# Scan phase: state ring widened to five slots, and the second channel half of the SSM output accumulated into DRAM by DMA, state by state

A Trainium2 kernel in raw Bass, reviewed for correctness before it was run.

## The reference

~~~python
import numpy as np
import jax
import jax.numpy as jnp
def _softmax(x, axis=-1):
    return jax.nn.softmax(x, axis=axis)
def _gelu(x):
    return jax.nn.gelu(x, approximate=True)
def _silu(x):
    return jax.nn.silu(x)
def _sigmoid(x):
    return jax.nn.sigmoid(x)
def _layernorm(x, axis=-1, eps=1e-05):
    m = jnp.mean(x, axis=axis, keepdims=True)
    v = jnp.var(x, axis=axis, keepdims=True)
    return (x - m) / jnp.sqrt(v + eps)
def _scatter_add(tgt, idx, src, axis=0):
    return tgt.at[idx].add(src)
def _segment_sum(src, seg, n):
    return jax.ops.segment_sum(src, seg, n)
kernel_name = 'mk_decoder_postln_d1_seqx_r4_af7456'
def setup_inputs(seed: int=0):
    np.random.seed(seed)
    _w = jnp.asarray
    def _rec_inputs():
        import jax
        import jax.numpy as jnp
        _rk = jax.random.key(seed)
        x = 2.818e-05 + 1 * jax.random.normal(jax.random.fold_in(_rk, 1), (4, 512, 512), jnp.float32)
        _lenS = 512 - jax.random.randint(jax.random.fold_in(_rk, 7), (4,), 0, max(1, 512 // 4) + 1, jnp.int32)
        _lenS2 = 512 - jax.random.randint(jax.random.fold_in(_rk, 8), (4,), 0, max(1, 512 // 4) + 1, jnp.int32)
        _ctx_1024P = jax.random.normal(jax.random.fold_in(_rk, 11), (4, 16, 256), jnp.float32)
        _ctx_1024c = jax.random.dirichlet(jax.random.fold_in(_rk, 511), 0.3 * jnp.ones((16,), jnp.float32), (4, 512))
        _ctx_1024t = jnp.einsum('bsk,bkd->bsd', _ctx_1024c, _ctx_1024P)
        _ctx_1024t = _ctx_1024t * jax.lax.rsqrt(jnp.mean(jnp.square(_ctx_1024t)) + 1e-12) * 0.953939
        ctx_1024 = 7.22013e-05 + 1.00017 * (_ctx_1024t + 0.3 * jax.random.normal(jax.random.fold_in(_rk, 611), (4, 512, 256), jnp.float32))
        return (x, ctx_1024)
    x, ctx_1024 = _rec_inputs()
    def _L0_attn_setup():
        import jax, jax.numpy as jnp
        import numpy as np
        import math
        H = 16
        KV = 8
        D = 128
        HID = 512
        LAYER_IDX = 1
        LAMBDA_INIT = 0.8 - 0.6 * math.exp(-0.3 * LAYER_IDX)
        EPS = 1e-05
        key = jax.random.key(seed)
        ks = jax.random.split(key, 8)
        B, S = (2, 512)
        op_size = H * D + 2 * KV * D
        return {'hidden_states': jax.random.normal(ks[0], (B, S, HID), jnp.float32), 'Wqkv_w': jax.random.normal(ks[1], (op_size, HID), jnp.float32) * 0.02, 'Wqkv_b': jnp.zeros((op_size,), jnp.float32), 'lambda_q1': jax.random.normal(ks[2], (D,), jnp.float32) * 0.1, 'lambda_k1': jax.random.normal(ks[3], (D,), jnp.float32) * 0.1, 'lambda_q2': jax.random.normal(ks[4], (D,), jnp.float32) * 0.1, 'lambda_k2': jax.random.normal(ks[5], (D,), jnp.float32) * 0.1, 'subln_w': jnp.ones((2 * D,), jnp.float32), 'out_w': jax.random.normal(ks[6], (HID, H * D), jnp.float32) * 0.02, 'out_b': jnp.zeros((HID,), jnp.float32)}
    _L0_attn_all = _L0_attn_setup()
    _L0_attn_in = {k: v for k, v in _L0_attn_all.items() if k in ('Wqkv_w', 'Wqkv_b', 'lambda_q1', 'lambda_k1', 'lambda_q2', 'lambda_k2', 'subln_w', 'out_w', 'out_b')}
    del _L0_attn_all
    def _L0_xattn_setup():
        import jax, jax.numpy as jnp
        import numpy as np
        B_, L_, D_MODEL = (4, 512, 256)
        D_STATE, D_CONV, EXPAND = (16, 4, 2)
        D_INNER = EXPAND * D_MODEL
        DT_RANK = (D_MODEL + 15) // 16
        def silu(x):
            return x * jax.nn.sigmoid(x)
        key = jax.random.key(seed)
        ks = jax.random.split(key, 10)
        f32 = jnp.float32
        hidden_states = jax.random.normal(ks[0], (B_, L_, D_MODEL), dtype=f32)
        z = jax.random.normal(ks[1], (B_, D_INNER, L_), dtype=f32)
        in_proj_w = jax.random.normal(ks[2], (D_INNER, D_MODEL), dtype=f32) * 0.02
        conv_w = jax.random.normal(ks[3], (D_INNER, 1, D_CONV), dtype=f32) * 0.1
        conv_b = jax.random.normal(ks[4], (D_INNER,), dtype=f32) * 0.02
        x_proj_w = jax.random.normal(ks[5], (DT_RANK + 2 * D_STATE, D_INNER), dtype=f32) * 0.02
        dt_proj_w = jax.random.uniform(ks[6], (D_INNER, DT_RANK), dtype=f32, minval=-DT_RANK ** (-0.5), maxval=DT_RANK ** (-0.5))
        dt = jnp.exp(jax.random.uniform(ks[7], (D_INNER,), dtype=f32, minval=np.log(0.001), maxval=np.log(0.1)))
        dt_proj_b = jnp.log(jnp.expm1(dt))
        A_log = jnp.log(jnp.broadcast_to(jnp.arange(1, D_STATE + 1, dtype=f32), (D_INNER, D_STATE)))
        D = jnp.ones((D_INNER,), f32)
        return {'hidden_states': hidden_states, 'z': z, 'in_proj_w': in_proj_w, 'conv_w': conv_w, 'conv_b': conv_b, 'x_proj_w': x_proj_w, 'dt_proj_w': dt_proj_w, 'dt_proj_b': dt_proj_b, 'A_log': A_log, 'D': D}
    _L0_xattn_all = _L0_xattn_setup()
    _L0_xattn_in = {k: v for k, v in _L0_xattn_all.items() if k in ('in_proj_w', 'conv_w', 'conv_b', 'x_proj_w', 'dt_proj_w', 'dt_proj_b', 'A_log', 'D')}
    del _L0_xattn_all
    def _L0_ffn_setup():
        import jax, jax.numpy as jnp
        import numpy as np
        B, S, EMB = (4, 512, 512)
        LAT, HID = (128, 256)
        E, K = (16, 8)
        SCALE = 2.5
        def _w(key, shape, fan_in):
            return jax.random.normal(key, shape, jnp.float32) * fan_in ** (-0.5)
        def _sqrelu(x):
            return jnp.square(jax.nn.relu(x))
        key = jax.random.key(seed)
        ks = jax.random.split(key, 11)
        return {'x': jax.random.normal(ks[0], (B, S, EMB), jnp.float32), 'sw1': _w(ks[1], (HID, EMB), EMB), 'swg': _w(ks[2], (HID, EMB), EMB), 'sw2': _w(ks[3], (EMB, HID), HID), 'rw1': _w(ks[4], (E, HID, LAT), LAT), 'rwg': _w(ks[5], (E, HID, LAT), LAT), 'rw2': _w(ks[6], (E, LAT, HID), HID), 'Wg': _w(ks[7], (E, EMB), EMB), 'Wdown': _w(ks[8], (LAT, EMB), EMB), 'Wup': _w(ks[9], (EMB, LAT), LAT), 'biases': jnp.zeros((E,), jnp.float32)}
    _L0_ffn_all = _L0_ffn_setup()
    _L0_ffn_in = {k: v for k, v in _L0_ffn_all.items() if k in ('sw1', 'swg', 'sw2', 'rw1', 'rwg', 'rw2', 'Wg', 'Wdown', 'Wup', 'biases')}
    del _L0_ffn_all
    return {'x': x, 'ctx_1024': ctx_1024, 'L0_attn_Wqkv_w': _L0_attn_in['Wqkv_w'], 'L0_attn_Wqkv_b': _L0_attn_in['Wqkv_b'], 'L0_attn_lambda_q1': _L0_attn_in['lambda_q1'], 'L0_attn_lambda_k1': _L0_attn_in['lambda_k1'], 'L0_attn_lambda_q2': _L0_attn_in['lambda_q2'], 'L0_attn_lambda_k2': _L0_attn_in['lambda_k2'], 'L0_attn_subln_w': _L0_attn_in['subln_w'], 'L0_attn_out_w': _L0_attn_in['out_w'], 'L0_attn_out_b': _L0_attn_in['out_b'], 'L0_xattn_in_proj_w': _L0_xattn_in['in_proj_w'], 'L0_xattn_conv_w': _L0_xattn_in['conv_w'], 'L0_xattn_conv_b': _L0_xattn_in['conv_b'], 'L0_xattn_x_proj_w': _L0_xattn_in['x_proj_w'], 'L0_xattn_dt_proj_w': _L0_xattn_in['dt_proj_w'], 'L0_xattn_dt_proj_b': _L0_xattn_in['dt_proj_b'], 'L0_xattn_A_log': _L0_xattn_in['A_log'], 'L0_xattn_D': _L0_xattn_in['D'], 'L0_ffn_sw1': _L0_ffn_in['sw1'], 'L0_ffn_swg': _L0_ffn_in['swg'], 'L0_ffn_sw2': _L0_ffn_in['sw2'], 'L0_ffn_rw1': _L0_ffn_in['rw1'], 'L0_ffn_rwg': _L0_ffn_in['rwg'], 'L0_ffn_rw2': _L0_ffn_in['rw2'], 'L0_ffn_Wg': _L0_ffn_in['Wg'], 'L0_ffn_Wdown': _L0_ffn_in['Wdown'], 'L0_ffn_Wup': _L0_ffn_in['Wup'], 'L0_ffn_biases': _L0_ffn_in['biases']}
def reference(x, ctx_1024, L0_attn_Wqkv_w, L0_attn_Wqkv_b, L0_attn_lambda_q1, L0_attn_lambda_k1, L0_attn_lambda_q2, L0_attn_lambda_k2, L0_attn_subln_w, L0_attn_out_w, L0_attn_out_b, L0_xattn_in_proj_w, L0_xattn_conv_w, L0_xattn_conv_b, L0_xattn_x_proj_w, L0_xattn_dt_proj_w, L0_xattn_dt_proj_b, L0_xattn_A_log, L0_xattn_D, L0_ffn_sw1, L0_ffn_swg, L0_ffn_sw2, L0_ffn_rw1, L0_ffn_rwg, L0_ffn_rw2, L0_ffn_Wg, L0_ffn_Wdown, L0_ffn_Wup, L0_ffn_biases):
    import jax
    import jax.numpy as jnp
    def _L0_attn_ref(hidden_states, Wqkv_w, Wqkv_b, lambda_q1, lambda_k1, lambda_q2, lambda_k2, subln_w, out_w, out_b):
        import jax, jax.numpy as jnp
        import numpy as np
        import math
        H = 16
        KV = 8
        D = 128
        HID = 512
        LAYER_IDX = 1
        LAMBDA_INIT = 0.8 - 0.6 * math.exp(-0.3 * LAYER_IDX)
        EPS = 1e-05
        B, S, _ = hidden_states.shape
        qkv = hidden_states @ Wqkv_w.T + Wqkv_b
        q, k, v = jnp.split(qkv, [H * D, H * D + KV * D], axis=-1)
        q = q.reshape(B, S, H // 2, 2, D)
        k = k.reshape(B, S, KV // 2, 2, D)
        v = v.reshape(B, S, KV // 2, 2 * D)
        rep = H // KV
        k = jnp.repeat(k, rep, axis=2)
        v = jnp.repeat(v, rep, axis=2)
        scale = D ** (-0.5)
        causal = jnp.tril(jnp.ones((S, S), bool))
        neg = jnp.finfo(jnp.float32).min
        def attn_map(qi, ki):
            s = jnp.einsum('bqhd,bkhd->bhqk', qi, ki) * scale
            s = jnp.where(causal, s, neg)
            return jax.nn.softmax(s, axis=-1)
        p1 = attn_map(q[:, :, :, 0], k[:, :, :, 0])
        p2 = attn_map(q[:, :, :, 1], k[:, :, :, 1])
        lam1 = jnp.exp(jnp.sum(lambda_q1 * lambda_k1))
        lam2 = jnp.exp(jnp.sum(lambda_q2 * lambda_k2))
        lam = lam1 - lam2 + LAMBDA_INIT
        p = p1 - lam * p2
        o = jnp.einsum('bhqk,bkhe->bqhe', p, v)
        rms = jax.lax.rsqrt(jnp.mean(o * o, axis=-1, keepdims=True) + EPS)
        o = o * rms * subln_w
        o = o * (1.0 - LAMBDA_INIT)
        o = o.reshape(B, S, H * D)
        return o @ out_w.T + out_b
    def _L0_xattn_ref(hidden_states, z, in_proj_w, conv_w, conv_b, x_proj_w, dt_proj_w, dt_proj_b, A_log, D):
        import jax, jax.numpy as jnp
        import numpy as np
        B_, L_, D_MODEL = (4, 512, 256)
        D_STATE, D_CONV, EXPAND = (16, 4, 2)
        D_INNER = EXPAND * D_MODEL
        DT_RANK = (D_MODEL + 15) // 16
        def silu(x):
            return x * jax.nn.sigmoid(x)
        Bsz, L, _ = hidden_states.shape
        d_inner, _, d_conv = conv_w.shape
        dt_rank = dt_proj_w.shape[1]
        d_state = A_log.shape[1]
        x = jnp.einsum('bld,ed->bel', hidden_states, in_proj_w)
        xc = jax.lax.conv_general_dilated(x, conv_w, window_strides=(1,), padding=[(d_conv - 1, 0)], feature_group_count=d_inner, dimension_numbers=('NCH', 'OIH', 'NCH'))
        x = silu(xc + conv_b[None, :, None])
        x_dbl = jnp.einsum('bdl,ed->bel', x, x_proj_w)
        dt_low, Bm, Cm = jnp.split(x_dbl, [dt_rank, dt_rank + d_state], axis=1)
        dt = jnp.einsum('brl,dr->bdl', dt_low, dt_proj_w)
        dt = jax.nn.softplus(dt + dt_proj_b[None, :, None])
        A = -jnp.exp(A_log)
        dt_t = jnp.moveaxis(dt, -1, 0)
        B_t = jnp.moveaxis(Bm, -1, 0)
        C_t = jnp.moveaxis(Cm, -1, 0)
        u_t = jnp.moveaxis(x, -1, 0)
        def step(state, inp):
            d, b, c, u = inp
            dA = jnp.exp(d[..., None] * A)
            state = state * dA + (d * u)[..., None] * b[:, None, :]
            y = jnp.einsum('bdn,bn->bd', state, c)
            return (state, y)
        state0 = jnp.zeros((Bsz, d_inner, d_state), x.dtype)
        _, ys = jax.lax.scan(step, state0, (dt_t, B_t, C_t, u_t))
        y = jnp.moveaxis(ys, 0, 2)
        y = y + D[None, :, None] * x
        y = y * silu(z)
        return jnp.swapaxes(y, 1, 2)
    def _L0_ffn_ref(x, sw1, swg, sw2, rw1, rwg, rw2, Wg, Wdown, Wup, biases):
        import jax, jax.numpy as jnp
        import numpy as np
        B, S, EMB = (4, 512, 512)
        LAT, HID = (128, 256)
        E, K = (16, 8)
        SCALE = 2.5
        def _w(key, shape, fan_in):
            return jax.random.normal(key, shape, jnp.float32) * fan_in ** (-0.5)
        def _sqrelu(x):
            return jnp.square(jax.nn.relu(x))
        b, s, d = x.shape
        x2 = x.reshape(-1, d)
        shared = x2 @ sw1.T * _sqrelu(x2 @ swg.T) @ sw2.T
        xl = x2 @ Wdown.T
        probas = jax.nn.sigmoid(x2 @ Wg.T)
        _, idx = jax.lax.top_k(probas + biases, K)
        p = jnp.take_along_axis(probas, idx, axis=-1)
        p = p / p.sum(-1, keepdims=True) * SCALE
        T = x2.shape[0]
        w_dense = jnp.zeros((T, E), x2.dtype).at[jnp.arange(T)[:, None], idx].add(p)
        acc = jnp.zeros_like(xl)
        for e in range(E):
            ye = xl @ rw1[e].T * _sqrelu(xl @ rwg[e].T) @ rw2[e].T
            acc = acc + w_dense[:, e:e + 1] * ye
        out = shared + acc @ Wup.T
        return out.reshape(b, s, d)
    x = _layernorm(x + _L0_attn_ref(x, L0_attn_Wqkv_w, L0_attn_Wqkv_b, L0_attn_lambda_q1, L0_attn_lambda_k1, L0_attn_lambda_q2, L0_attn_lambda_k2, L0_attn_subln_w, L0_attn_out_w, L0_attn_out_b), axis=-1)
    x = _layernorm(x + _L0_xattn_ref(ctx_1024, x, L0_xattn_in_proj_w, L0_xattn_conv_w, L0_xattn_conv_b, L0_xattn_x_proj_w, L0_xattn_dt_proj_w, L0_xattn_dt_proj_b, L0_xattn_A_log, L0_xattn_D), axis=-1)
    x = _layernorm(x + _L0_ffn_ref(x, L0_ffn_sw1, L0_ffn_swg, L0_ffn_sw2, L0_ffn_rw1, L0_ffn_rwg, L0_ffn_rw2, L0_ffn_Wg, L0_ffn_Wdown, L0_ffn_Wup, L0_ffn_biases), axis=-1)
    return x
_drawn_inputs = setup_inputs
def setup_inputs(seed=0):
    import zlib
    import numpy as np
    out = dict(_drawn_inputs(seed))
    spreads = {'L0_attn_Wqkv_b': (0.0, 0.1),
     'L0_attn_subln_w': (1.0, 0.2),
     'L0_attn_out_b': (0.0, 0.1),
     'L0_xattn_D': (1.0, 0.6),
     'L0_ffn_biases': (0.0, 0.1)}
    factors = {'L0_attn_lambda_q2': 3.225,
     'L0_xattn_x_proj_w': 8.0,
     'L0_xattn_dt_proj_w': 8.0,
     'L0_xattn_dt_proj_b': 8.0,
     'L0_xattn_A_log': 8.0}
    for name, (base, spread) in spreads.items():
        noise = np.random.default_rng([zlib.crc32(name.encode()), seed]).standard_normal(out[name].shape)
        drawn = base * np.exp(spread * noise) if base else spread * noise
        out[name] = jnp.asarray(drawn.astype(out[name].dtype))
    for name, factor in factors.items():
        out[name] = (out[name] * factor).astype(out[name].dtype)
    return out
~~~

## The kernel before

This version passed the check below.

Parts that the change does not touch are left out, as marked.

~~~python
import math
from contextlib import ExitStack
import concourse.bass as bass
from concourse import mybir
F32 = mybir.dt.float32
F32R = mybir.dt.float32r
BF16 = mybir.dt.bfloat16
ALU = mybir.AluOpType
ACT = mybir.ActivationFunctionType
AX = mybir.AxisListType
P = 128
B, T, HID = 4, 512, 512
KT = HID // P
TT = T // P
G = 4
HD = 128
E2 = 2 * HD
QC, KC, VC = 4 * HD, 2 * HD, E2
GC = QC + KC + VC
LAMBDA_INIT = 0.8 - 0.6 * math.exp(-0.3)
SCALE = HD ** -0.5
EPS = 1e-5
NEG = -1e30
CT = 4
NS = 16
RANK = 16
TAPS = 4
CTX = 256
NE = 16
LAT = 128
TOPK = 8
ROUTE_SCALE = 2.5
ATANH = (2.0000000078777487, 0.6666631593508026, 0.40024853723499904,
         0.27961418834331303, 0.2817465726538725)
WGT = 0
SW1 = WGT + KT * NE
SWG = SW1 + KT * 256
SW2 = SWG + KT * 256
WDN = SW2 + 2 * HID
WUP = WDN + KT * LAT
RW = WUP + HID
WCOLS = RW + NE * 768
# ... lines 43 to 58 left out
def setup(nc, d, s):
    with ExitStack() as ctx:
        def sb(name, shape, dt=F32):
            return ctx.enter_context(nc.sbuf_tensor(name, shape, dt))
# ... lines 63 to 67 left out
        sems = [ctx.enter_context(nc.semaphore(n)) for n in
# ... lines 69 to 109 left out
def scan_inputs(nc, d, s, ctx, place, banks, ahead):
# ... lines 111 to 138 left out
    S = {n: ctx.enter_context(nc.semaphore("in_" + n)) for n in names}
    CH = KT * T // 2
    def half(buf, h):
        return buf[:, 2 * h:2 * h + 2, :]
    def sync(sp):
# ... lines 144 to 343 left out
    def vector(dve):
# ... lines 345 to 360 left out
        def reciprocal(b, h):
            if b >= 0:
                dve.wait_ge(S["guess_done"], 2 * b + h + 1)
                step(nc.vector.scalar_tensor_tensor(half(z2, h), half(e, h), 2.0, half(psV, h), ALU.add, ALU.mult))
                nc.vector.scalar_tensor_tensor(half(z2, h), half(z2, h), 2.0, half(psV, h),
                                               ALU.subtract, ALU.mult).then_inc(S["recip_done"], 1)
        def silu(b, h):
            if b < B:
                dve.wait_ge(S["tanh_done"], CT * b + 2 * h + 2)
                dve.wait_ge(S["conv_step"], 16 * b + 8 * h + 8)
                if b >= 2:
                    dve.wait_ge(S["dtu_done"], 2 * (b - 2) + h + 1)
                    dve.wait_ge(S["ud_done"], CT * (b - 1))
                nc.vector.scalar_tensor_tensor(half(u[:, b % 2], h), half(th, h), 1.0, half(psX, h),
                                               ALU.add, ALU.mult).then_inc(S["u_done"], 1)
        def softplus(b, h):
            if b < 0:
                return
            dve.wait_ge(S["square_done"], 2 * b + h + 1)
            q = half(psV, h)
            for n in (3, 2, 1):
                step(nc.vector.scalar_tensor_tensor(q, q, ATANH[n], half(z2, h), ALU.add, ALU.mult))
            step(nc.vector.scalar_tensor_tensor(q, q, ATANH[0], half(z, h), ALU.add, ALU.mult))
            if b > 0:
                dve.wait_ge(S[f"dt_stored{h}"], 16 * b)
                dve.wait_ge(S["dtu_done"], 2 * (b - 1) + h + 1)
            nc.vector.scalar_tensor_tensor(half(dt, h), half(v, h), 0.0, q, ALU.max, ALU.subtract) \
                .then_inc(S["dt_done"], 1)
        dve.wait_ge(S["cols_loaded"], 16)
# ... lines 390 to 412 left out
        dve.wait_ge(S["dtu_stored1"], 16 * (B - 1))
        nc.vector.tensor_tensor(half(dtu, 1), half(dt, 1), half(u[:, (B - 1) % 2], 1), ALU.mult) \
            .then_inc(S["dtu_last"], 1)
    return S, (sync, tensor, scalar, gpsimd, vector)
Q_TILES = (1, 2, 0, 3)
IT = G * B
NU_ATT = 8 * IT
NM = 4 * IT
NPROJ = 8 * IT
AHEAD = 7
TILE_COL = (QC, QC + HD, 0, HD, 2 * HD, 3 * HD, QC + KC, QC + KC + HD)
NPIECE = B * CT * NS
NSTATE = B * NS
NDRIVE = 2 * NSTATE
NB = 2
NSTAGE = 12
def split_pairs(g):
    table = {}
    for c in range(8):
        at = 8 * (4 * g - 1) + (c - 5 if c < 6 else c - 4)
        table[at] = 12 * g + c
    return table
W_AT = {}
for _g in range(1, G):
    W_AT.update(split_pairs(_g))
VB_AT = {8 * (4 * _g - 1) + 4: _g for _g in range(1, G)}
class Place:
    def __init__(self, nc, at=None):
        self.nc, self.where, self.mark = nc, {}, None
        self.at = (nc.sbuf_base + 31) // 32 * 32 if at is None else at
    def __call__(self, name, shape, dt=F32):
        t = self.nc.alloc_sbuf_tensor_at(name, shape, dt, offset=self.at)
        self.where[name] = self.at
        self.at += (4 * math.prod(shape[1:]) + 31) // 32 * 32
        return t
    def over(self, name, other, shape):
        return self.nc.alloc_sbuf_tensor_at(other, shape, F32, offset=self.where[name])
def attend_and_scan(nc, d, s, ctx, place, banks, early):
# ... lines 451 to 467 left out
    rms = sb("rms", [P, 2, 2])
    tmp = sb("rms_tmp", [P, 2])
    nrm = sb("nrm", [P, 2, 2])
    fac = sb("fac", [P, 2, 2])
    place.mark = place.at
    kT = pair("kT", [P, 2, 2, T])
    qT = pair("qT", [P, 2, 4, T])
    Bn = sb("Bn", [P, NB, T])
    st = sb("state", [P, 4, 2, T])
    prob = sb("prob", [P, 2, T])
    pT = pair("pT", [P, 2, TT, P])
    hT = pair("hT", [P, 4, P])
    head = sb("head", [P, 2, E2])
    v = pair("v", [P, 2, TT, E2])
    acc = sb("acc_sb", [P, 2, HID])
    y = sb("y_sb", [P, CT, T])
    ow = pair("ow", [P, 4, HID])
    Cn = sb("Cn", [P, NB, T])
    dt = sb("dt_sb", [P, CT, T])
    dtu = sb("dtu_sb", [P, CT, T])
    psS = banks[:, 0:4, :].rearrange("p (a b) t -> p a b t", a=2)
    def proj_bank(r):
        return banks[:, 4 + r % 3 if r < AHEAD else 4, :]
    psPV = banks[:, 5, :].rearrange("p (h e) -> p h e", h=2)
    psO = banks[:, 6, :]
    dA = banks[:, 7, :]
    names = ("bias_loaded", "bias_scaled", "subln_scaled", "one_done", "stage_loaded0", "stage_loaded1",
             "stage_hi", "stage_lo", "vb_loaded", "vb_hi", "vb_lo", "xa_loaded", "xb_loaded",
             "proj_done", "proj_hi", "proj_lo", "scores_done", "max_done", "exp_done", "comb_step", "probs_done",
             "pt_done", "pt_hi", "pt_lo", "pv_done", "sq_done", "var_done", "var_step", "ln_done", "guess_done",
             "rms_step", "head_done", "ot_done", "ot_hi", "ot_lo", "out_done", "acc_done",
             "acc_loaded0", "acc_loaded1", "acc_stored0", "acc_stored1",
             "dt_loaded0", "dt_loaded1", "dtu_loaded0", "dtu_loaded1", "y_added0", "y_added1",
             "b_loaded0", "b_loaded1", "c_loaded0", "c_loaded1",
             "dA_done", "dbu_done", "scan_done", "gated", "piece_done")
    S = {n: ctx.enter_context(nc.semaphore(n)) for n in names}
    def f32(ap):
        return ap.bitcast(F32)
    def three(out, lhs, rhs, at_l, at_r, start, stop):
        nc.tensor.matmul(out, at_l(lhs[0]), at_r(rhs[0]), start=start, stop=False)
        nc.tensor.matmul(out, at_l(lhs[0]), at_r(rhs[1]), start=False, stop=False)
        return nc.tensor.matmul(out, at_l(lhs[1]), at_r(rhs[0]), start=False, stop=stop)
    def width(u):
        return (Q_TILES[u % 8 // 2] + 1) * P
    def half(buf, h):
        return buf[:, 2 * h:2 * h + 2, :].rearrange("p c t -> p (c t)")
    def load_stage(sp, n):
        g, c = divmod(n, NSTAGE)
        buf = stage[:, n % 2, :]
        if n >= 2:
            sp.wait_ge(S["stage_lo"], n - 1)
        if c < 8:
            src = d["w"][g].rearrange("p (k n) -> p k n", k=KT)[:, :, TILE_COL[c]:TILE_COL[c] + HD]
            sp.dma_start(buf.rearrange("p (k n) -> p k n", k=KT), src) \
                .then_inc(S[f"stage_loaded{n % 2}"], 16)
        else:
            sp.dma_start(buf, d["ow"][g][:, (c - 8) * HID:(c - 7) * HID]) \
                .then_inc(S[f"stage_loaded{n % 2}"], 16)
    def load_vb(sp, g):
        if g > 0:
            sp.wait_ge(S["vb_lo"], g)
        sp.dma_start(vraw[:, :], d["v_bias"][g:g + 1, :]).then_inc(S["vb_loaded"], 16)
# ... lines 530 to 534 left out
    def load_half(sp, buf, name, b, h):
        sp.dma_start(half(buf, h), d[name][b][:, 2 * h * T:2 * (h + 1) * T]) \
            .then_inc(S[f"{name}_loaded{h}"], 16)
    def load_b(sp, n):
        b, r = divmod(n, NS)
        sp.dma_start(Bn[:, n % NB, :], d["bc"][b][r:r + 1, :].broadcast_to([P, T])) \
            .then_inc(S[f"b_loaded{n % NB}"], 16)
    def load_c(sp, n):
        b, r = divmod(n, NS)
        sp.dma_start(Cn[:, n % NB, :], d["bc"][b][NS + r:NS + r + 1, :].broadcast_to([P, T])) \
            .then_inc(S[f"c_loaded{n % NB}"], 16)
    def ahead_scan(sp, F):
        for h in range(2):
            sp.wait_ge(F[f"dtu_stored{h}"], 16)
            load_half(sp, dtu, "dtu", 0, h)
            sp.wait_ge(F[f"dt_stored{h}"], 16)
            load_half(sp, dt, "dt", 0, h)
# ... lines 552 to 569 left out
    def sync(sp, F):
        def acc_rows(name, m):
            row = (m // TT % B * TT + Q_TILES[m % TT]) * P
            return d[name][row:row + P, :]
        def load_acc(m):
            sp.dma_start(acc[:, m % 2, :], acc_rows("x" if m < NM // G else "acc", m)) \
                .then_inc(S[f"acc_loaded{m % 2}"], 16)
        def store_acc(m):
# ... lines 578 to 586 left out
        for p in range(NM + 2):
            b, r = divmod(p, NS)
            if p == NM - 2:
                early["sync"](sp, S)
            if p < NM and p % 4 == 0 and p // 4 + 1 < IT:
                sp.wait_ge(S["proj_done"], 2 * p + 7)
                load_x(sp, p // 4 + 1, 0)
                sp.wait_ge(S["proj_done"], 2 * p + 8)
                load_x(sp, p // 4 + 1, 1)
            if r == NS - 1 and b + 1 < B:
                sp.wait_ge(S["dA_done"], 64 * (b + 1) - 2)
                load_half(sp, dt, "dt", b + 1, 0)
            if 2 * p + 4 in W_AT and W_AT[2 * p + 4] % NSTAGE < 2:
                load_stage(sp, W_AT[2 * p + 4])
            if 2 * p + 5 in W_AT and W_AT[2 * p + 5] % NSTAGE < 2:
                load_stage(sp, W_AT[2 * p + 5])
            if 2 * p + 4 in VB_AT:
                load_vb(sp, VB_AT[2 * p + 4])
            if 2 * p in W_AT:
                load_stage(sp, W_AT[2 * p] + 2)
            if 1 <= p < NSTATE - 1:
                sp.wait_ge(S["gated"], 2 * p)
                load_c(sp, p + 1)
            if r == NS - 1 and b + 1 < B:
                sp.wait_ge(S["dbu_done"], 2 * NS * (b + 1))
                load_half(sp, dtu, "dtu", b + 1, 1)
                sp.wait_ge(S["dA_done"], 64 * (b + 1))
                load_half(sp, dt, "dt", b + 1, 1)
            if p >= 2:
                store_acc(p - 2)
            if p + 2 < NSTATE:
                sp.wait_ge(S["dbu_done"], 2 * p + 2)
                load_b(sp, p + 2)
            if 2 * p + 1 in W_AT:
                load_stage(sp, W_AT[2 * p + 1] + 2)
            if p % 16 == 1 and p < NM:
                load_stage(sp, NSTAGE * (p // 16) + 10)
                load_stage(sp, NSTAGE * (p // 16) + 11)
            if r == NS - 2 and b + 1 < B:
                sp.wait_ge(S["dbu_done"], 2 * NS * (b + 1) - 1)
                load_half(sp, dtu, "dtu", b + 1, 0)
            if 2 <= p < NM:
                sp.wait_ge(S[f"acc_stored{p % 2}"], 16 * (p // 2))
                load_acc(p)
        for h in range(2):
            sp.wait_ge(S[f"acc_stored{h}"], 16 * NM // 2)
            sp.wait_ge(S[f"y_added{h}"], 16 * B)
    def tensor(pe, F, blocks=None):
        def project(r):
            it, c = divmod(r, 8)
            g, j = divmod(it, B)
            if r >= AHEAD:
                pe.wait_ge(S["proj_lo"], r)
            elif r >= 3:
                pe.wait_ge(S["proj_lo"], r - 2)
            psP = proj_bank(r)
            if c < 2:
                pe.wait_ge(S[("xa_loaded", "xb_loaded")[c]], 32 * (it + 1))
            if j == 0:
                pe.wait_ge(S["stage_lo"], NSTAGE * g + (1, 1, 2, 3, 4, 5, 7, 7)[c] + 1)
            if c < 2:
                for m in range(2):
# ... lines 649 to 652 left out
            elif c < 6:
                c0 = TILE_COL[c]
                for k in range(KT):
                    mm = three(psP[:, :], w, x, lambda a: a[:, k, c0:c0 + HD], lambda a: a[:, k, :],
                               k == 0, k == KT - 1)
            else:
                if c == 6 and j == 0:
                    pe.wait_ge(S["vb_lo"], g + 1)
                for t in range(2):
# ... lines 662 to 669 left out
        def scores(u):
            it, n = divmod(u, 8)
            qt, h = Q_TILES[n // 2], n % 2
            wd = (qt + 1) * P
# ... lines 674 to 689 left out
        def values(m):
            it, n = divmod(m, 4)
            nk = Q_TILES[n] + 1
            if n == 0:
# ... lines 694 to 747 left out
    def scalar(act, F, stages=None, blocks=()):
        def stage_high(n):
            g, c = divmod(n, NSTAGE)
            act.wait_ge(S[f"stage_loaded{n % 2}"], 16 * (n // 2 + 1))
            if c < 8:
                if g > 0:
                    act.wait_ge(S["proj_done"], 8 * (4 * g - 1) + (1, 1, 2, 3, 4, 5, 7, 7)[c] + 1)
                nc.scalar.activation(w[0][:, :, TILE_COL[c]:TILE_COL[c] + HD],
                                     stage[:, n % 2, :].rearrange("p (k n) -> p k n", k=KT), ACT.Copy,
                                     scale=SCALE if 2 <= c < 6 else 1.0).then_inc(S["stage_hi"], 1)
            else:
                t = c - 8
# ... lines 760 to 906 left out
    def vector(dve, F, stages=None, blocks=()):
# ... lines 908 to 925 left out
        def proj_low(r):
# ... lines 927 to 929 left out
            if c < 2:
                for m in range(2):
                    hi, lo = (k_[:, it % 2, m, c * CTX:(c + 1) * CTX] for k_ in kT)
                    ins = nc.vector.scalar_tensor_tensor(lo, psP[:, m * CTX:(m + 1) * CTX],
                                                         bias[:, it // B, 4 + m:5 + m], f32(hi),
                                                         ALU.add, ALU.subtract)
                ins.then_inc(S["proj_lo"], 1)
            elif c < 6:
                hi, lo = (q_[:, it % 2, c - 2, :] for q_ in qT)
                nc.vector.scalar_tensor_tensor(lo, psP[:, :], bias[:, it // B, c - 2:c - 1], f32(hi),
                                               ALU.add, ALU.subtract).then_inc(S["proj_lo"], 1)
            else:
                t = 2 * (c - 6)
                dst = [v[n][:, it % 2, t:t + 2, :].rearrange("p a b -> p (a b)") for n in range(2)]
# ... lines 944 to 949 left out
        def combine(u):
# ... lines 951 to 959 left out
            nc.vector.scalar_tensor_tensor(prob[:, u % 2, 0:wd], psS[:, u % 2, 1, 0:wd], coef[:, one_],
                                           prob[:, u % 2, 0:wd], ALU.mult, ALU.add) \
                .then_inc(S["probs_done"], 1)
        def turned_low(u):
# ... lines 964 to 969 left out
        def variance(m):
            dve.wait_ge(S["sq_done"], 3 * m + 3)
            for h in range(2):
                nc.vector.tensor_scalar(var[:, m % 2, h:h + 1], msq[:, m % 2, h:h + 1],
                                        nrm[:, m % 2, h:h + 1], None, ALU.add).then_inc(S["var_done"], 1)
        def refine(m):
            dve.wait_ge(S["guess_done"], m + 1)
# ... lines 977 to 982 left out
                nc.vector.tensor_scalar(fac[:, m % 2, h:h + 1], tmp[:, h:h + 1], 1.5, rms[:, m % 2, h:h + 1],
                                        ALU.subtract, ALU.mult).then_inc(S["rms_step"], 1)
        def heads_low(m):
            dve.wait_ge(S["ot_hi"], m + 1)
            nc.vector.tensor_tensor(hT[1][:, :, :].rearrange("p r t -> p (r t)"), psO[:, :],
                                    f32(hT[0][:, :, :].rearrange("p r t -> p (r t)")),
                                    ALU.subtract).then_inc(S["ot_lo"], 1)
        def accumulate(m):
            dve.wait_ge(S["out_done"], m + 1)
            dve.wait_ge(S[f"acc_loaded{m % 2}"], 16 * (m // 2 + 1))
            nc.vector.tensor_tensor(acc[:, m % 2, :], psO[:, :], acc[:, m % 2, :], ALU.add) \
                .then_inc(S["acc_done"], 1)
        def scan(i):
            dve.wait_ge(S["dA_done"], i + 1)
            dve.wait_ge(S["dbu_done"], i // 2 + 1)
            row = st[:, i // 2 % 4, i % 2, :]
            nc.vector.tensor_tensor_scan(row, dA[:, :], row, 0.0, ALU.mult, ALU.add) \
                .then_inc(S["scan_done"], 1)
        def start(n):
            stage_low(n)
            if n == 3:
                vb_low(0)
        if stages is not None:
            for n in stages:
                start(n)
            for r in blocks:
                if r == 0:
                    dve.wait_ge(F["xs_stored"], 32 * B)
                proj_low(r)
            return
        for r in range(4, 6):
# ... lines 1014 to 1016 left out
        for p in range(NM + 2):
# ... lines 1018 to 1028 left out
            if 2 * p in VB_AT:
                vb_low(VB_AT[2 * p])
            if p % 16 == 2 and p < NM:
                stage_low(NSTAGE * (p // 16) + 10)
                stage_low(NSTAGE * (p // 16) + 11)
# ... lines 1034 to 1047 left out
            if p < NM:
                turned_low(2 * p)
            if p % 16 == 1 and p < NM:
                stage_low(NSTAGE * (p // 16) + 8)
                stage_low(NSTAGE * (p // 16) + 9)
# ... lines 1053 to 1055 left out
                proj_low(2 * p + 1 + AHEAD)
            if 2 * p + 1 in W_AT:
                stage_low(W_AT[2 * p + 1])
            if 1 <= p <= NM:
                heads_low(p - 1)
    def ahead_scaled(dve):
        dve.wait_ge(S["bias_loaded"], 32)
        nc.vector.tensor_scalar(subln[:, :], subln[:, :], LAMBDA_INIT - 1.0, None, ALU.mult) \
            .then_inc(S["subln_scaled"], 1)
        nc.vector.tensor_scalar(bias[:, :, 0:4], bias[:, :, 0:4], SCALE, None, ALU.mult) \
            .then_inc(S["bias_scaled"], 1)
        nc.vector.tensor_copy(one[:, :], s["ones"][0:1, :]).then_inc(S["one_done"], 1)
        dve.wait_ge(S["bias_scaled"], 1)
        dve.wait_ge(S["subln_scaled"], 1)
    def gpsimd(pool, F, first=False):
        def added(k):
            return k + 1 - 2 * (k // (2 * NS)) - min(k % (2 * NS) + 1, 2)
        def drive(k):
            state, h = divmod(k, 2)
            b, r = divmod(state, NS)
            pool.wait_ge(S[f"b_loaded{state % NB}"], 16 * (state // NB + 1))
            if r == 0:
                pool.wait_ge(S[f"dtu_loaded{h}"], 16 * (b + 1))
            if k >= 4 and (k - 4) // 2 % NS == 0:
                pool.wait_ge(S["gated"], k - 3)
            elif k >= 4:
                pool.wait_ge(S["piece_done"], added(k - 4))
            nc.gpsimd.tensor_tensor(st[:, k % 4], dtu[:, 2 * h:2 * h + 2, :],
                                    Bn[:, state % NB, :].unsqueeze(1).broadcast_to([P, 2, T]),
                                    ALU.mult).then_inc(S["dbu_done"], 1)
        if first:
            pool.wait_ge(F["z_done"], 2 * B)
            pool.wait_ge(F["dtu_done"], 2 * (B - 1))
            pool.wait_ge(F["ud_done"], CT * (B - 1))
            pool.wait_ge(F["xdbl_ps"], B)
            for k in range(3):
                drive(k)
            return
        pool.wait_ge(F["y_stored"], 32 * B)
        for h in range(2):
            pool.wait_ge(F[f"dt_stored{h}"], 16 * B)
        for k in range(NDRIVE):
            state, h = divmod(k, 2)
            b, r = divmod(state, NS)
            pool.wait_ge(S["scan_done"], 2 * k + 2)
            pool.wait_ge(S[f"c_loaded{state % NB}"], 16 * (state // NB + 1))
            if r == 0:
                if b > 0:
                    pool.wait_ge(S[f"y_added{h}"], 16 * b)
                to = y[:, 2 * h:2 * h + 2, :]
            else:
                to = st[:, k % 4]
            nc.gpsimd.tensor_tensor(to, st[:, k % 4],
                                    Cn[:, state % NB, :].unsqueeze(1).broadcast_to([P, 2, T]),
                                    ALU.mult).then_inc(S["gated"], 1)
            if r > 0:
                pool.wait_ge(S["gated"], k + 1)
                nc.gpsimd.tensor_tensor(y[:, 2 * h:2 * h + 2, :], y[:, 2 * h:2 * h + 2, :],
                                        st[:, k % 4], ALU.add).then_inc(S["piece_done"], 1)
            if k + 3 < NDRIVE:
                drive(k + 3)
            if r == NS - 1:
                pool.wait_ge(S["piece_done"], added(k))
                nc.gpsimd.dma_start(d["y"][b][:, 2 * h * T:2 * (h + 1) * T], half(y, h), accum_op=ALU.add) \
                    .then_inc(S[f"y_added{h}"], 16)
    def ahead_gpsimd(pool, F):
        gpsimd(pool, F, True)
    ahead = {"sync": ahead_sync, "scan": ahead_scan, "x": ahead_x, "project": tensor, "rows": ahead_rows, "scaled": ahead_scaled, "scalar": scalar, "vector": vector, "gpsimd": ahead_gpsimd}
    return S, ahead, (sync, tensor, scalar, gpsimd, vector)
PE_AT = {
    3: (("shared", 0), ("shared", 1), ("output", 0),),
    4: (("shared", 2), ("shared", 3),),
    6: (("output", 1), ("output", 2),),
    13: (("output", 3),),
    18: (("turn", 0),),
    19: (("turn", 1),),
    21: (("turn", 2),),
    24: (("turn", 3),),
    29: (("x2T", 0), ("x2T", 1), ("x2T", 2),),
    31: (("x2T", 3),),
    33: (("gate0", 0),),
}
ACT_AT = {
# ... lines 1139 to 1150 left out
POOL_AT = {
# ... lines 1152 to 1164 left out
DVE_AT = {
# ... lines 1166 to 1194 left out
LAST_KINDS = ("x3", "stats3", "var3", "newton3", "norm3")
STORE_AT = 12
UNITS = [("s", 0, t) for t in range(2)] + [("e", e, t) for e in range(NE) for t in range(2)]
NU = len(UNITS)
LAG = 3
BASE, EXPERT = 832, 768
CHUNKS = [(BASE * n, BASE * (n + 1)) for n in range(5)] + [(RW + EXPERT * e, RW + EXPERT * (e + 1)) for e in range(NE)]
NCH = len(CHUNKS)
SLOT = [n % 3 for n in range(8)] + [(3, 4, 0, 1)[n % 4] for n in range(NCH - 8)]
USES = [SLOT[:n].count(SLOT[n]) for n in range(NCH)]
EARLY = 10
SPLIT_AT = {0: (10,), 1: (11, 12)}
SPLIT_AT.update({n: (n + 11,) for n in range(2, 10)})
def expert_phase(nc, d, s, ctx, place, banks):
# ... lines 1209 to 1215 left out
    X = [sb(f"x{n}", [P, TT, HID]) for n in range(2)]
# ... lines 1217 to 1256 left out
    S = {n: ctx.enter_context(nc.semaphore("ffn_" + n)) for n in names}
# ... lines 1258 to 1366 left out
    def prepare_dve(dve, step, b, kind, n):
        if kind in ("stats1", "stats2"):
            dve.wait_ge(S["x0_done" if kind == "stats1" else "x2_added"], TT * b + n + 1)
            step(nc.vector.bn_stats(stats[:, n, :], xw[:, n, :]))
            step(nc.vector.bn_aggr(mv[:, n, :], stats[:, n, :]))
        elif kind in ("var1", "var2"):
            nc.vector.tensor_scalar(var[:, :], mv[:, :, 1], EPS, None, ALU.add).then_inc(S["var_done"], 1)
        elif kind == "newton1":
            refine(dve, step, b, 1)
# ... lines 1376 to 1385 left out
        elif kind == "gmul":
            dve.wait_ge(S["tanh_done"], CT * b + n + 1)
            dve.wait_ge(S["yx_done"], CT * b + n + 1)
            nc.vector.scalar_tensor_tensor(yg[:, n, :], psM[:, :], 1.0, yg[:, n, :], ALU.add, ALU.mult) \
                .then_inc(S["yg_done"], 1)
        elif kind == "turn":
            dve.wait_ge(S["ygT_done"], TT * b + n + 1)
            nc.vector.scalar_tensor_tensor(xw[:, n, :], turn_bank(b, n), 0.5, xw[:, n, :], ALU.mult, ALU.add) \
                .then_inc(S["x2_added"], 1)
        elif kind == "x2T":
# ... lines 1396 to 1398 left out
    def prepare_pool(pool, b, kind, n):
        if kind == "x0":
            pool.wait_ge(S[f"acc_loaded{n // 2}"], 16 * (b + 1))
            nc.gpsimd.tensor_tensor(xw[:, n, :], xw[:, n, :], outb[:, :], ALU.add).then_inc(S["x0_done"], 1)
        elif kind == "yx":
            pool.wait_ge(S["y_loaded"], 16 * (b + 1))
            pool.wait_ge(S["norm_done"], TT * b + n + 1)
            nc.gpsimd.tensor_tensor(yg[:, n, :], yg[:, n, :], xw[:, n, :], ALU.mult).then_inc(S["yx_done"], 1)
    def at(table, n, kinds):
        return [piece for piece in table.get(n, ()) if piece[0] in kinds]
    gring = []
    for b in range(B):
        for n in range(NU):
            gring += [("up", b, n)]
            gring += [("xl", b, 0)] if n == 0 else []
            gring += [("sh", b, t) for _, t in at(PE_AT, n, ("shared",))]
            gring += [("out", b - 1, t) for _, t in at(PE_AT, n, ("output",))] if b > 0 else []
    gring += [("out", B - 1, t) for t in range(TT)]
    G_AT = {user: i for i, user in enumerate(gring)}
    def gbank(*user):
        return psG[:, G_AT[user] % 2, :]
    def wait_gbank(eng, *user):
        i = G_AT[user] - 2
        if i >= 0:
# ... lines 1423 to 1427 left out
            elif kind == "sh":
                eng.wait_ge(S["shared_added"], TT * b + n + 1)
            else:
                eng.wait_ge(S["x3_done"], TT * b + n + 1)
    def routed(b, n):
# ... lines 1433 to 1435 left out
            sp.wait_ge(S["out_done"], TT * b + t + 1)
            sp.dma_start(d["out"].rearrange("(b t p) n -> b t p n", b=B, p=P)[b, t], X[b % 2][:, t, :]) \
                .then_inc(S["stored"], 16)
    def last_norm(eng, engine, b, t):
        eng.wait_ge(S["last_refined"], b + 1)
        x = X[b % 2]
        engine.tensor_scalar(x[:, t, :], x[:, t, :], last_mv[:, t, 0:1], last_rstd[:, t:t + 1],
                             ALU.subtract, ALU.mult).then_inc(S["out_done"], 1)
    def first_loads(sp, A):
        sp.wait_ge(A["proj_done"], NPROJ)
        sp.wait_ge(A["stage_lo"], NSTAGE * G)
        load_x(sp, 0, 0)
        sp.dma_start(outb[:, :], d["out_b"].broadcast_to([P, HID])).then_inc(S["rows_loaded"], 16)
        load_x(sp, 0, 1)
        sp.dma_start(rbias[:, :], d["route_b"].broadcast_to([P, NE])).then_inc(S["rows_loaded"], 16)
        for h in range(2):
            sp.wait_ge(A[f"y_added{h}"], 16)
        load_y(sp, 0)
        for n in range(2):
            load_chunk(sp, n)
    def sync(sp, A):
        for n in range(2, EARLY + 1):
            load_chunk(sp, n)
        for b in range(B):
            sp.wait_ge(S["wT_sb"], b + 1)
            sp.dma_start(d["wT"][b], wT).then_inc(S["wT_stored"], 16)
            sp.wait_ge(S["wT_stored"], 16 * (b + 1))
            for e in range(NE):
                E = NE * b + e
                if E >= 3:
                    sp.wait_ge(S["weighted"], 2 * (E - 2))
                sp.dma_start(wb[:, E % 3, :], d["wT"][b][e:e + 1, :].broadcast_to([P, T])) \
                    .then_inc(S[f"wb_loaded{E % 3}"], 16)
                if e == 2 and b + 1 < B:
                    sp.wait_ge(S["up_done"], NU * b + 2)
                    for h in range(2):
                        load_x(sp, b + 1, h)
                    if b == 0:
                        for n in range(EARLY + 1, NCH):
                            load_chunk(sp, n)
                    else:
                        sp.wait_ge(S["ygT_done"], TT * (b + 1))
                        load_y(sp, b + 1)
                if e == 5 and b == 0:
                    sp.wait_ge(S["cw_lo"], NCH)
                    load_y(sp, 1)
                if e == STORE_AT and b > 0:
                    store_out(sp, b - 1)
        store_out(sp, B - 1)
        sp.wait_ge(S["stored"], 16 * TT * B)
    def tensor(pe, A):
        def up(b, n):
            kind, e, t = UNITS[n]
            N = NU * b + n
            wait_gbank(pe, "up", b, n)
            if kind == "s":
                if n == 0:
                    pe.wait_ge(S["x2T_lo"], KT * (b + 1))
                outs = ((gbank("up", b, n), SWG), (psU[:, N % 4, :], SW1))
            else:
                if b == 0:
                    pe.wait_ge(S["cw_lo"], 5 + e + 1)
                outs = ((gbank("up", b, n), RW + EXPERT * e + 256), (psU[:, N % 4, :], RW + EXPERT * e))
            for gu, (out, w0) in enumerate(outs):
                if gu == 1 and N >= 4:
                    pe.wait_ge(S["hid_lo"], N - 3)
                if kind == "s":
                    for k in range(KT):
                        mm = three(out, cw, x2T,
                                   lambda a: a[:, w0 + k * 256 + t * P:w0 + k * 256 + (t + 1) * P],
                                   lambda a: a[:, k, :], k == 0, k == KT - 1)
                else:
                    mm = three(out, cw, xl, lambda a: a[:, w0 + t * P:w0 + (t + 1) * P],
                               lambda a: a[:, :], True, True)
                mm.then_inc(S["g_done" if gu == 0 else "up_done"], 1)
        def down(b, n):
            _, e, t = UNITS[n]
            N = NU * b + n
# ... lines 1514 to 1519 left out
        def shared(b, t):
            N = NU * b
# ... lines 1522 to 1559 left out
        for b in range(B):
            for n in range(NU):
# ... lines 1562 to 1564 left out
                if n == 0:
# ... lines 1566 to 1570 left out
                    if b > 0:
                        down(b - 1, NU - 1)
                for _, t in at(PE_AT, n, ("shared",)):
                    shared(b, t)
                if b > 0:
                    for _, t in at(PE_AT, n, ("output",)):
                        output(b - 1, t)
                if b + 1 < B:
                    for piece in at(PE_AT, n, ("turn", "x2T", "gate0")):
                        prepare_pe(pe, b + 1, *piece)
                if n - LAG >= 2:
# ... lines 1582 to 1588 left out
    def scalar(act, A):
        def relu_square(b, n):
            N = NU * b + n
# ... lines 1592 to 1599 left out
        def high(b, n):
            N = NU * b + n
# ... lines 1602 to 1606 left out
            elif b > 0:
                act.wait_ge(S["down_done"], routed(b - 1, NU - 3 + n) + 1)
            nc.scalar.copy(hid[0][:, N % 3, :], psU[:, N % 4, :]).then_inc(S["hid_hi"], 1)
        def lat_high(b):
            act.wait_ge(S["down_done"], (NU - 2) * (b + 1))
            if b + 1 < B:
                act.wait_ge(S["up_done"], NU * (b + 1) + 2)
            nc.scalar.copy(lat[0], psA[:, :]).then_inc(S["lat_hi"], 1)
        def last_guess(b):
            act.wait_ge(S["last_var"], b + 1)
            nc.scalar.activation(last_rstd[:, :], last_var[:, :], ACT.Ln).then_inc(S["last_ln"], 1)
            act.wait_ge(S["last_ln"], b + 1)
            nc.scalar.activation(last_rstd[:, :], last_rstd[:, :], ACT.Exp, scale=-0.5).then_inc(S["last_guess"], 1)
        guess(act, 0, 1)
        act.wait_ge(A["acc_done"], NM)
        for n in range(2):
            act.wait_ge(A[f"y_added{n}"], 16 * B)
        for n in range(2):
            act.wait_ge(A[f"acc_stored{n}"], 16 * NM // 2)
        act.wait_ge(A["proj_lo"], NPROJ)
        chunk_high(act, 0)
        prepare_act(act, 0, "tanh", 0)
        prepare_act(act, 0, "tanh", 1)
        chunk_high(act, 1)
        prepare_act(act, 0, "tanh", 2)
        prepare_act(act, 0, "tanh", 3)
        for n in range(2, 6):
            chunk_high(act, n)
        guess(act, 0, 2)
        for n in range(KT):
            prepare_act(act, 0, "x2T", n)
        chunk_high(act, 6)
# ... lines 1639 to 1643 left out
        for b in range(B):
            for n in range(NU):
                if n == 0 and b > 0:
                    high(b - 1, NU - 1)
                if n == 1:
# ... lines 1649 to 1662 left out
                if b == 0:
                    for m in SPLIT_AT.get(n, ()):
                        chunk_high(act, m)
                if b > 0 and at(ACT_AT, n, ("guess3",)):
                    last_guess(b - 1)
                if b + 1 < B:
                    for piece in at(ACT_AT, n, ("guess1", "tanh", "guess2", "norm2", "x2T", "gate0")):
                        prepare_act(act, b + 1, *piece)
            if b + 1 < B:
# ... lines 1672 to 1675 left out
    def gpsimd(pool):
# ... lines 1677 to 1683 left out
        for b in range(B):
            for n in range(NU):
                _, e, t = UNITS[n]
                if n >= 2:
                    E = NE * b + e
                    N = NU * b + n
# ... lines 1690 to 1708 left out
    def vector(dve, A):
# ... lines 1710 to 1729 left out
        def low(b, n):
            N = NU * b + n
# ... lines 1732 to 1734 left out
        def prod(b, n):
            N = NU * b + n
# ... lines 1737 to 1754 left out
        def end(b, kind, t):
# ... lines 1756 to 1764 left out
            elif kind == "newton3":
# ... lines 1766 to 1768 left out
                sstep(nc.vector.tensor_tensor(w, w, v, ALU.mult))
                nc.vector.scalar_tensor_tensor(y, w, 1.5, y, ALU.add, ALU.mult).then_inc(S["last_refined"], 1)
            elif kind == "norm3":
                last_norm(dve, nc.vector, b, t)
# ... lines 1773 to 1822 left out
def layer(nc, d):
    with ExitStack() as ctx:
        def sb(name, shape, dt=F32):
            return ctx.enter_context(nc.sbuf_tensor(name, shape, dt))
# ... lines 1827 to 1832 left out
        banks = ctx.enter_context(nc.psum_tensor("banks", [P, 8, T], F32))
# ... lines 1834 to 1863 left out
def lay_out(inputs):
# ... lines 1865 to 1870 left out
    NQ, NK = G * QC, G * KC
# ... lines 1872 to 1904 left out
SCRATCH = {"acc": (B * T, HID), "dt": (B, P, CT * T), "dtu": (B, P, CT * T),
           "bc": (B, 2 * NS, T), "xs": (B, 2, P, KT * T), "y": (B, P, CT * T), "wT": (B, NE, T)}
def kernel(**inputs):
# ... lines 1908 to 1912 left out
    for name, a in lay_out(inputs).items():
        a = np.ascontiguousarray(a)
        arrays[f"in_{name}"] = a
        d[name] = nc.dram_tensor(f"in_{name}", a.shape, mybir.dt.from_np(a.dtype), kind="ExternalInput").ap()
    for name, shape in SCRATCH.items():
        d[name] = nc.dram_tensor(f"scratch_{name}", shape, F32, kind="Internal").ap()
    d["out"] = nc.dram_tensor("out", (B * T, HID), F32, kind="ExternalOutput").ap()
# ... lines 1920 to 1923 left out
~~~

## The change

The Pool engine is relieved of half of its additions. For channel tiles 2 and 3 each gated state product now goes straight from its ring slot to `d["y"]` through an accumulating DMA, while tiles 0 and 1 are still summed in SBUF and added once per batch. The 4 KiB per partition freed by halving `y_sb` becomes a fifth ring slot, so a product can stay in its slot while its DMA drains. The second half's completion is counted on two semaphores that alternate with the state's parity, and every consumer waits on the new counts.

~~~diff
--- before.py
+++ after.py
@@ -424,8 +424,9 @@
 NPIECE = B * CT * NS
 NSTATE = B * NS
 NDRIVE = 2 * NSTATE
 NB = 2
+RING = 5
 NSTAGE = 12
 def split_pairs(g):
     table = {}
     for c in range(8):
@@ -479,9 +480,10 @@
     hT = pair("hT", [P, 4, P])
     head = sb("head", [P, 2, E2])
     v = pair("v", [P, 2, TT, E2])
     acc = sb("acc_sb", [P, 2, HID])
-    y = sb("y_sb", [P, CT, T])
+    y = sb("y_sb", [P, 2, T])
+    st_more = sb("state_more", [P, 1, 2, T])
     ow = pair("ow", [P, 4, HID])
     Cn = sb("Cn", [P, NB, T])
     dt = sb("dt_sb", [P, CT, T])
     dtu = sb("dtu_sb", [P, CT, T])
@@ -496,9 +498,9 @@
              "proj_done", "proj_hi", "proj_lo", "scores_done", "max_done", "exp_done", "comb_step", "probs_done",
              "pt_done", "pt_hi", "pt_lo", "pv_done", "sq_done", "var_done", "var_step", "ln_done", "guess_done",
              "rms_step", "head_done", "ot_done", "ot_hi", "ot_lo", "out_done", "acc_done",
              "acc_loaded0", "acc_loaded1", "acc_stored0", "acc_stored1",
-             "dt_loaded0", "dt_loaded1", "dtu_loaded0", "dtu_loaded1", "y_added0", "y_added1",
+             "dt_loaded0", "dt_loaded1", "dtu_loaded0", "dtu_loaded1", "y_added0", "y_added10", "y_added11",
              "b_loaded0", "b_loaded1", "c_loaded0", "c_loaded1",
              "dA_done", "dbu_done", "scan_done", "gated", "piece_done")
     S = {n: ctx.enter_context(nc.semaphore(n)) for n in names}
     def f32(ap):
@@ -510,8 +512,11 @@
     def width(u):
         return (Q_TILES[u % 8 // 2] + 1) * P
     def half(buf, h):
         return buf[:, 2 * h:2 * h + 2, :].rearrange("p c t -> p (c t)")
+    def ring(k):
+        at = k % RING
+        return st[:, at] if at < 4 else st_more[:, at - 4]
     def load_stage(sp, n):
         g, c = divmod(n, NSTAGE)
         buf = stage[:, n % 2, :]
         if n >= 2:
@@ -629,9 +634,10 @@
                 sp.wait_ge(S[f"acc_stored{p % 2}"], 16 * (p // 2))
                 load_acc(p)
         for h in range(2):
             sp.wait_ge(S[f"acc_stored{h}"], 16 * NM // 2)
-            sp.wait_ge(S[f"y_added{h}"], 16 * B)
+            sp.wait_ge(S[f"y_added1{h}"], 16 * NSTATE // 2)
+        sp.wait_ge(S["y_added0"], 16 * B)
     def tensor(pe, F, blocks=None):
         def project(r):
             it, c = divmod(r, 8)
             g, j = divmod(it, B)
@@ -994,9 +1000,9 @@
                 .then_inc(S["acc_done"], 1)
         def scan(i):
             dve.wait_ge(S["dA_done"], i + 1)
             dve.wait_ge(S["dbu_done"], i // 2 + 1)
-            row = st[:, i // 2 % 4, i % 2, :]
+            row = ring(i // 2)[:, i % 2, :]
             nc.vector.tensor_tensor_scan(row, dA[:, :], row, 0.0, ALU.mult, ALU.add) \
                 .then_inc(S["scan_done"], 1)
         def start(n):
             stage_low(n)
@@ -1067,21 +1073,26 @@
         nc.vector.tensor_copy(one[:, :], s["ones"][0:1, :]).then_inc(S["one_done"], 1)
         dve.wait_ge(S["bias_scaled"], 1)
         dve.wait_ge(S["subln_scaled"], 1)
     def gpsimd(pool, F, first=False):
-        def added(k):
-            return k + 1 - 2 * (k // (2 * NS)) - min(k % (2 * NS) + 1, 2)
+        def wait_free(k):
+            state, h = divmod(k, 2)
+            b, r = divmod(state, NS)
+            if h == 1:
+                pool.wait_ge(S[f"y_added1{state % 2}"], 16 * (state // 2 + 1))
+            elif r == 0:
+                pool.wait_ge(S["gated"], k + 1)
+            else:
+                pool.wait_ge(S["piece_done"], (NS - 1) * b + r)
         def drive(k):
             state, h = divmod(k, 2)
             b, r = divmod(state, NS)
             pool.wait_ge(S[f"b_loaded{state % NB}"], 16 * (state // NB + 1))
             if r == 0:
                 pool.wait_ge(S[f"dtu_loaded{h}"], 16 * (b + 1))
-            if k >= 4 and (k - 4) // 2 % NS == 0:
-                pool.wait_ge(S["gated"], k - 3)
-            elif k >= 4:
-                pool.wait_ge(S["piece_done"], added(k - 4))
-            nc.gpsimd.tensor_tensor(st[:, k % 4], dtu[:, 2 * h:2 * h + 2, :],
+            if k >= RING:
+                wait_free(k - RING)
+            nc.gpsimd.tensor_tensor(ring(k), dtu[:, 2 * h:2 * h + 2, :],
                                     Bn[:, state % NB, :].unsqueeze(1).broadcast_to([P, 2, T]),
                                     ALU.mult).then_inc(S["dbu_done"], 1)
         if first:
             pool.wait_ge(F["z_done"], 2 * B)
@@ -1098,27 +1109,33 @@
             state, h = divmod(k, 2)
             b, r = divmod(state, NS)
             pool.wait_ge(S["scan_done"], 2 * k + 2)
             pool.wait_ge(S[f"c_loaded{state % NB}"], 16 * (state // NB + 1))
-            if r == 0:
+            to = ring(k)
+            if h == 0 and r == 0:
                 if b > 0:
-                    pool.wait_ge(S[f"y_added{h}"], 16 * b)
-                to = y[:, 2 * h:2 * h + 2, :]
-            else:
-                to = st[:, k % 4]
-            nc.gpsimd.tensor_tensor(to, st[:, k % 4],
+                    pool.wait_ge(S["y_added0"], 16 * b)
+                to = y[:, :, :]
+            nc.gpsimd.tensor_tensor(to, ring(k),
                                     Cn[:, state % NB, :].unsqueeze(1).broadcast_to([P, 2, T]),
                                     ALU.mult).then_inc(S["gated"], 1)
-            if r > 0:
+            if h == 0 and r > 0:
                 pool.wait_ge(S["gated"], k + 1)
-                nc.gpsimd.tensor_tensor(y[:, 2 * h:2 * h + 2, :], y[:, 2 * h:2 * h + 2, :],
-                                        st[:, k % 4], ALU.add).then_inc(S["piece_done"], 1)
+                nc.gpsimd.tensor_tensor(y[:, :, :], y[:, :, :], ring(k), ALU.add) \
+                    .then_inc(S["piece_done"], 1)
             if k + 3 < NDRIVE:
                 drive(k + 3)
-            if r == NS - 1:
-                pool.wait_ge(S["piece_done"], added(k))
-                nc.gpsimd.dma_start(d["y"][b][:, 2 * h * T:2 * (h + 1) * T], half(y, h), accum_op=ALU.add) \
-                    .then_inc(S[f"y_added{h}"], 16)
+            if h == 1:
+                pool.wait_ge(S["gated"], k + 1)
+                if r > 0:
+                    wait_free(k - 2)
+                nc.gpsimd.dma_start(d["y"][b][:, 2 * T:4 * T],
+                                    ring(k).rearrange("p c t -> p (c t)"), accum_op=ALU.add) \
+                    .then_inc(S[f"y_added1{state % 2}"], 16)
+            elif r == NS - 1:
+                pool.wait_ge(S["piece_done"], (NS - 1) * (b + 1))
+                nc.gpsimd.dma_start(d["y"][b][:, 0:2 * T], y[:, :, :].rearrange("p c t -> p (c t)"),
+                                    accum_op=ALU.add).then_inc(S["y_added0"], 16)
     def ahead_gpsimd(pool, F):
         gpsimd(pool, F, True)
     ahead = {"sync": ahead_sync, "scan": ahead_scan, "x": ahead_x, "project": tensor, "rows": ahead_rows, "scaled": ahead_scaled, "scalar": scalar, "vector": vector, "gpsimd": ahead_gpsimd}
     return S, ahead, (sync, tensor, scalar, gpsimd, vector)
@@ -1447,10 +1464,11 @@
         load_x(sp, 0, 0)
         sp.dma_start(outb[:, :], d["out_b"].broadcast_to([P, HID])).then_inc(S["rows_loaded"], 16)
         load_x(sp, 0, 1)
         sp.dma_start(rbias[:, :], d["route_b"].broadcast_to([P, NE])).then_inc(S["rows_loaded"], 16)
-        for h in range(2):
-            sp.wait_ge(A[f"y_added{h}"], 16)
+        sp.wait_ge(A["y_added0"], 16)
+        for odd in range(2):
+            sp.wait_ge(A[f"y_added1{odd}"], 16 * NS // 2)
         load_y(sp, 0)
         for n in range(2):
             load_chunk(sp, n)
     def sync(sp, A):
@@ -1618,10 +1636,11 @@
             act.wait_ge(S["last_ln"], b + 1)
             nc.scalar.activation(last_rstd[:, :], last_rstd[:, :], ACT.Exp, scale=-0.5).then_inc(S["last_guess"], 1)
         guess(act, 0, 1)
         act.wait_ge(A["acc_done"], NM)
+        act.wait_ge(A["y_added0"], 16 * B)
         for n in range(2):
-            act.wait_ge(A[f"y_added{n}"], 16 * B)
+            act.wait_ge(A[f"y_added1{n}"], 16 * NSTATE // 2)
         for n in range(2):
             act.wait_ge(A[f"acc_stored{n}"], 16 * NM // 2)
         act.wait_ge(A["proj_lo"], NPROJ)
         chunk_high(act, 0)
~~~

## The check

The check is the build for the chip, then a run in the instruction-level simulator with its race detector on. The run must end, and the outputs must be finite and agree with the reference within bounds. The ways it can end:

A. it passes
B. a data race: two accesses to the same memory (SBUF, PSUM or DRAM) that nothing orders, a PSUM bank conflict among them
C. a semaphore race: a wait that different increments can meet, or an increment or clear that is not ordered with a wait and can change what the wait sees
D. deadlock or hang: instructions wait on each other for ever, whether the build finds the cycle, the simulator stops, or the run times out
E. NaN or inf turns up in an output or on the way
F. wrong values: finite, but they differ from the reference by more than the check allows
G. a read of memory that was never written or still holds another tile's data, or an access out of bounds
H. the build refuses the kernel: no space, an operand or instruction that the hardware rules do not allow, or a check of the builder such as low-precision accumulation
I. the chip stops the program with an error

## The review, before the run

**DRAM accumulation, half 1 (highest risk).** All 16 DMAs of a batch read and rewrite `d["y"][b][:, 2 * T:4 * T]`, so they must run strictly one after another.
- Before each issue with `r > 0`, `wait_free(k - 2)` waits for the previous state's full count, `16 * (state // 2 + 1)` on its parity semaphore.
- With `r == 0` the region is a new batch's.
- The base written earlier is covered by `pool.wait_ge(F["y_stored"], 32 * B)`.
- Half 0 uses other columns.

**Semaphore sharing.** State n+2 reuses state n's semaphore.
- For `r > 0`, n+1 was awaited, and n before that.
- At batch starts, state 16 (k=33) first runs `drive(36)`, which awaits k=31, state 15. State 14 was awaited before 15 was issued.
- So no two DMAs are in flight on one semaphore.

**Totals.** Each parity gets 32 DMAs, 512, matching `16 * NSTATE // 2`. Batch 0 gives 8 each, 128, matching `16 * NS // 2`. `y_added0` gets one DMA per batch, matching `16 * B`. `piece_done` now totals 60; its waits use `(NS - 1) * b + r` and `(NS - 1) * (b + 1)`, which are exact.

**Ring reuse.** `drive(k)` writes slot k%5, last used by k-5.
- Odd k-5 waits for its DMA.
- Even with `r == 0` waits for `gated`, because that product went to `y`.
- Other even ones wait for the add that read the slot.
- In iteration k, `drive(k + 3)` waits on k-2, whose DMA or add was issued two iterations earlier, so there is no cycle.
- `scan` uses the same `ring(i // 2)` and waits for `dbu_done`.
- The DMA read follows `gated >= k + 1`.

**`y` in SBUF (least trust).** The add at even k reads what the add at k-2 wrote.
- The old `drive(k+2)` awaited that add explicitly. The new one awaits k-3, a DMA, so before add k the latest explicit `piece_done` wait covers only k-4.
- Before add k there is still `pool.wait_ge(S["gated"], k + 1)`. Multiply k follows add k-2 in Pool's queue.
- Each Q7 core takes instructions in order, and an instruction completes only when all eight cores have finished (the Trainium skill, "GPSIMD Engine Reference"). Multiply k's completion therefore implies add k-2's.
- The passing version relied on the same thing. Its last drive was `drive(127)` in iteration 124, awaiting `added(123)`, so adds 126 and 127 followed adds 124 and 125 with only the `gated` wait between. The detector accepted that.
- At a new batch, overwriting `y` waits for `y_added0 >= 16 * b`.

**Space and overlays.** `y_sb` (4096 bytes) plus `state_more` (4096) equals the old 8192, so `ow`, `Cn`, `dt` and `dtu` keep their addresses. `state_more` is first written by `drive(4)` in iteration 1, behind the same Pool waits that guarded the old first write there (k=1: `y_stored`, `dt_stored`, `scan_done >= 4`).

**Expert phase.** When Pool finishes, the final DMA of `y` and k=127's DMA from slot 2 may still be in flight. `scalar` waits for all three counts before `chunk_high(act, 0)`, and `sync` waits for them before its later loads. The early loads ran while the state ring was live in the old version too, so they cannot lie on it. Some vector and Pool lines are not shown; one naming the removed meaning of `y_added1`, or the old `piece_done` total of 120, would break. All visible users were converted.

**DRAM readers.** `load_y(sp, 0)` waits for all 17 batch-0 DMAs. Later loads follow the closing waits in `sync`.

**Smaller points, found safe.**
- `load_b`, `load_c` and `dtu` reload counts depend on `dbu_done` and `gated`, whose order is unchanged.
- `ring(k)` is [P, 2, T] and merges to 1024 contiguous elements, the same DMA shape as before.
- Accumulate on the GpSimd queue is legal, fp32 to fp32, each destination element named once.
- `y` is fully written at `r == 0` before any add.
- One more semaphore is used.
- The order of fp32 additions changes only rounding.

Chances: A 0.86, B 0.05, C 0.01, D 0.02, E 0.005, F 0.02, G 0.01, H 0.02, I 0.005.

Forecast: A.

## The result

The version passed the check. It also gave the right result on a Trainium2 chip.

## Why

The version passed the check and gave the right result on the chip. No run with a part left out is shown, so the slips named below are worked out from the code and were not run.

**Accumulating DMAs into one DRAM region.** Sixteen DMAs per batch add into `d["y"][b][:, 2 * T:4 * T]`. The Trainium skill (DMA: Bandwidth & Descriptors) says an accumulate reads its destination and writes it later with nothing holding the bytes between, so two at once can lose additions.

Here they run one at a time. In odd iteration k from 3 to 123, `drive(k + 3)` calls `wait_free(k - 2)`, because 3 - RING = -2, and the DMA is issued only after that. The wait is the full count of the previous state, `16 * (state // 2 + 1)` on its parity semaphore. It holds across batch edges too: k=33 runs `drive(36)`, which awaits k=31.

The separate `if r > 0:` / `wait_free(k - 2)` before the DMA therefore repeats that wait for most states. It decides only where no drive is left, at k=125 and k=127. Without it, the DMA of k=125 could start while that of k=123 was still in flight. The last wait on this half would then be `drive(126)`'s, in iteration 123, for k=121. The fault could have lost additions of only the last three states of the last batch, k=123, 125 and 127.

**Slot reuse while a DMA reads.** Slot k % 5 is next written by `drive(k + 5)`, in iteration k+2. For odd k it waits for the DMA issued in iteration k, earlier in Pool's code, so there is no cycle. Waiting there on `gated` alone would have let the new drive overwrite the DMA's source. `scan` had to move to `ring(i // 2)` as well; with the old `% 4` it would have scanned slot 0 for k=4 while the product lay in `st_more`.

**Even slots.** With `r == 0` the product goes to `y`, so `gated >= k + 1` frees the slot. Otherwise `piece_done >= (NS - 1) * b + r` is exactly the number of the add that read the slot. `piece_done` now ends at 60 instead of 120; a wait left on the old `added(k)` formula could ask for more increments than ever come.

**The running sum `y`.** Add k reads what add k-2 wrote, and no explicit `piece_done` wait for k-2 stands before it. What stands there is `pool.wait_ge(S["gated"], k + 1)`, on a multiply that follows add k-2 in Pool's queue. Each core also reads only its own partitions. The passing version had the same pattern once: add 126 followed add 124 with only the `gated` wait between. A new batch overwrites `y` only after `y_added0` reaches `16 * b`.

**Counts outside Pool.** Each parity semaphore receives 32 × 16 = 512, matching `16 * NSTATE // 2`; batch 0 gives 8 × 16 = 128, matching `16 * NS // 2`. Since the DMAs are serial, 128 on both parities means all sixteen of batch 0 have landed before `load_y(sp, 0)`.

**Space.** 4096 bytes of `y_sb` plus 4096 of `state_more` replace 8192, so later buffers keep their offsets.

The evidence does not settle what the omitted expert-phase lines wait for before writing over the ring, beyond the fact that the run found no race. It also says nothing of speed.

## On a chip

Here a run on the chip also came out right, and the code makes each accumulate wait for the one before it on the same channel half. That unordered accumulates lose additions rests on the skill's DMA page; that one right run covers every timing rests on nothing shown.

## The review in hindsight

The forecast was right. The deciding step was to count each accumulate's wait against the previous DMA's full increment and to follow it over the batch edge at k=33.

One supporting claim was inexact: "adds 126 and 127 followed adds 124 and 125 with only the `gated` wait between". That holds for add 126. Before add 127, the old iteration 126 ran `pool.wait_ge(S["piece_done"], added(k))` at `r == NS - 1`, and added(126) = 119 already covers add 125. The precedent stands on one add, which is still enough to show that the check accepted the pattern.

The review also gave the `r > 0` wait as the general guard. `drive(k + 3)` already makes the same wait in every odd iteration up to k=123, apart from k=1, whose `drive(4)` needs no wait. The explicit line matters only at k=125 and k=127.

## What to carry to other kernels

When an SBUF accumulation becomes a chain of accumulating DMAs onto the same DRAM bytes, check that each issue waits for the full completion count of the one before, and that the source slot waits for the DMA and not just for the instruction that filled it. Work the last trips of a pipelined loop by hand: a wait that sits inside the prefetch step disappears when the prefetch runs out. When a semaphore is split or its producers thinned out, recount its total and convert every wait on it, in other phases too.
